# A change to a kernel

A Trainium2 kernel in raw Bass. Each change is traced through the code before it is run; then its result is given, and at the end why.

## The inputs

The reference program's inputs, by name, type and shape:

~~~text
L0_attn_x: float32 [8, 512, 128]
L0_attn_Wkqv: float32 [4, 128, 384]
L0_attn_Wm1: float32 [4, 128, 256]
L0_attn_bm1: float32 [4, 256]
L0_attn_Wm2: float32 [4, 128, 128]
L0_attn_bm2: float32 [4, 128]
L0_attn_gn_g: float32 [4, 128]
L0_attn_gn_b: float32 [4, 128]
L0_attn_Wf1: float32 [4, 128, 256]
L0_attn_bf1: float32 [4, 256]
L0_attn_Wf2: float32 [4, 256, 128]
L0_attn_bf2: float32 [4, 128]
L0_attn_ln_g: float32 [4, 128]
L0_attn_ln_b: float32 [4, 128]
L0_ffn_Wg: float32 [8, 128]
L0_ffn_We: float32 [8, 128, 128]
L0_ffn_be: float32 [8, 128]
~~~

## The kernel

This version passes the check below. Parts that the changes do not touch are left out, as marked.

~~~python
from contextlib import ExitStack
import concourse.bass as bass
from concourse import mybir
F32 = mybir.dt.float32
F32R = mybir.dt.float32r
ALU = mybir.AluOpType
ACT = mybir.ActivationFunctionType
AX = mybir.AxisListType
P = 128
EPS = 1e-5
AUG = P + 2
B1A, B1G, HALF_B1G, B2, GN_G, GN_B, BF1A, BF1B, BF2, LN_G, LN_B = range(11)
MIX, FEED, FINISH = slice(B1A, GN_G), slice(GN_G, LN_G), slice(LN_G, LN_B + 1)
def retention_moe(nc, x, Wkqv, Wm1, bm1, Wm2, bm2, gn_g, gn_b, Wf1, bf1, Wf2, bf2, ln_g, ln_b,
                  Wg, We, be, constants, out):
    NB, S, D = x.shape
    L = Wkqv.shape[0]
    E = Wg.shape[0]
    C = S // P
    ITEMS = NB * L
    CHUNKS = NB * C
    CE = C * E
    HALF = E // 2
    BATCH = NB // 2
    RC = BATCH * C
    assert D == P and C == 4 and ITEMS == CHUNKS and RC * E == P
    ctx = ExitStack()
    with ctx:
        def sb(name, *shape, dtype=F32):
            return ctx.enter_context(nc.sbuf_tensor(name, list(shape), dtype))
        def bank(name):
            return ctx.enter_context(nc.psum_tensor(name, [P, 512], F32))
        def sem(name):
            return ctx.enter_context(nc.semaphore(name))
        const = sb("const", P, 2 * P + C + E * E)
        ident, causal = const[:, 0:P], const[:, P:2 * P]
        row_norm = const[:, 2 * P:2 * P + C]
        norms = row_norm.rearrange("p (b c) -> p b c", b=2)
        earlier = const[:, 2 * P + C:]
# ... lines 40 to 43 left out
        wm2_raw = sb("wm2_raw", P, L, D)
        wf1_raw = sb("wf1_raw", P, L, 2 * D)
        wf2_raw = sb("wf2_raw", P, L, 2, D)
        kqv_t = sb("kqv_t", P, 2, 3 * D)
# ... lines 48 to 57 left out
        a_w = sb("a_w", P, D)
        b_w = sb("b_w", P, 2, 2 * D, dtype=F32R)
        w2_w = sb("w2_w", P, D)
        ln_w = sb("ln_w", P, 2, D)
        f1_w = sb("f1_w", P, 2, 2 * D, dtype=F32R)
        f2_w = sb("f2_w", P, 2, D)
        mix_p = sb("mix_p", P, 4)
        feed_p = sb("feed_p", P, 5)
        finish_p = sb("finish_p", P, 2)
# ... lines 67 to 73 left out
        den = sb("den", P, 3, 2, 2)
        o_tok = sb("o_tok", P, C, D)
        ot = sb("ot", P, 2, S, dtype=F32R)
        tanh_g = sb("tanh_g", P, S)
        a_in = sb("a_in", P, S)
        gated = sb("gated", P, S)
# ... lines 80 to 94 left out
        zt = sb("zt", P, S)
        z_tok = sb("z_tok", P, C, D)
        ln_stats = sb("ln_stats", P, C, 6)
        ln_mv = sb("ln_mv", P, C, 2)
        ln_var = sb("ln_var", P, C)
        ln_rstd = sb("ln_rstd", P, C)
# ... lines 101 to 122 left out
        sum_one = sb("sum_one", P, D)
        X1, X2, Y1, Y2, Z1, Z2 = (bank(b) for b in ("X1", "X2", "Y1", "Y2", "Z1", "Z2"))
        O = ctx.enter_context(nc.psum_tensor("O", [P, 2, 512], F32))
        X3, M1 = O[:, 0, :], O[:, 1, :]
        o_sums = O[:, :, 0:2 * AUG].rearrange("p b (c a) -> p b c a", c=2)
        def several(kind, names):
            return [kind(name) for name in names.split()]
        consts_in, kqv_in, wm1_in, w_in, rows_in, gate_in, experts_in, be_in, bc_in, ones_set = several(
            sem, "consts_in kqv_in wm1_in w_in rows_in gate_in experts_in be_in bc_in ones_set")
        turned, turned_set, folded, folded_set, params_t, params_set, gate_t, gate_set, expert_t, expert_rounded, expert_set = several(
            sem, "turned turned_set folded folded_set params_t params_set gate_t gate_set expert_t expert_rounded expert_set")
# ... lines 134 to 143 left out
        gt_set, past_one, past_two, past_set, scores_set = several(sem, "gt_set past_one past_two past_set scores_set")
        den_one, den_set, inv_set, o_set = several(sem, "den_one den_set inv_set o_set")
        ot_done, ot_set, gate_done, a_done, tanh_set, a_set, gated_set, mixed_set, mixed_done = several(
            sem, "ot_done ot_set gate_done a_done tanh_set a_set gated_set mixed_set mixed_done")
        gn_stats, gn_aggr, gn_means, gn_mean, gn_dev, gn_parts, gn_var, gn_veps, gn_rstd, gn_scale, gn_coef = several(
            sem, "gn_stats gn_aggr gn_means gn_mean gn_dev gn_parts gn_var gn_veps gn_rstd gn_scale gn_coef")
        gn_done, y_set, f1a_done, f1b_done, gelu_a, gelu_b, f2_done, z_set = several(
            sem, "gn_done y_set f1a_done f1b_done gelu_a gelu_b f2_done z_set")
        z_turned, ln_stats_set, ln_aggr, ln_veps, ln_rs, norm_set, h_turned, ht_set, scaled_set, ha_set = several(
            sem, "z_turned ln_stats_set ln_aggr ln_veps ln_rs norm_set h_turned ht_set scaled_set ha_set")
        a_loaded, mix_loaded, feed_loaded, finish_loaded = several(
            sem, "a_loaded mix_loaded feed_loaded finish_loaded")
        result_set = sem("result_set")
        z_tok_set, ln_off_set, weights_set, b_rounded, b_set, f1_rounded, f1_set, ot_parts, y_rounded, y_rest, chunk_rounded = several(
            sem, "z_tok_set ln_off_set weights_set b_rounded b_set f1_rounded f1_set ot_parts y_rounded y_rest chunk_rounded")
        class Item:
            def __init__(self, n, layer, count):
                self.n, self.k, self.layer, self.layers, self.count = n, n % NB, layer, layer + 1, count
            last = property(lambda self: self.count(self.n))
            now = property(lambda self: self.count(self.n + 1))
            next = property(lambda self: self.count(self.n + 1 + NB))
        def slots(eng, numbers, slot, turn=None):
            counts = {}
            def count(items):
                if items not in counts:
                    counts[items] = items if turn is None else eng.snap(NB * turn + items)
                return counts[items]
            def at(j):
                if turn is None and not 0 <= j < ITEMS:
                    return None
                return Item(j, j // NB if turn is None else turn + j // NB, count)
            for n in numbers:
                slot(n, at)
        def full_slots(eng, slot):
            with eng.Fori(0, L - 1) as turn:
                slots(eng, range(3, 3 + NB), slot, turn)
            slots(eng, range(ITEMS - NB + 3, ITEMS + 3), slot)
        def last_layer(item):
            return isinstance(item.layer, int) and item.layer == L - 1
        block = ctx.enter_context(nc.Block())
        @block.sync
        def _(sp):
# ... lines 186 to 200 left out
            sp.dma_start(wm2_raw[:, :, :], Wm2.rearrange("l p n -> p l n")).then_inc(w_in, 16)
            sp.dma_start(wf1_raw[:, :, :], Wf1.rearrange("l p n -> p l n")).then_inc(w_in, 16)
            sp.dma_start(wf2_raw[:, :, :, :], Wf2.rearrange("l (h p) n -> p l h n", h=2)).then_inc(w_in, 16)
            sp.wait_ge(ones_set, 1)
            for j in range(P // E):
                sp.dma_start(expert_b[E * j:E * j + E, j % C], be).then_inc(be_in, 16)
# ... lines 207 to 213 left out
        def _(pe):
            def product(dst, weights, moving):
                pe.matmul(dst, weights(0), moving(0), start=True, stop=False)
                pe.matmul(dst, weights(1), moving(0), start=False, stop=False)
                return pe.matmul(dst, weights(0), moving(1), start=False, stop=True)
            def turn_kqv(l):
                if l >= 2:
                    pe.wait_ge(turned_set, l - 1)
                for j in range(3):
                    mm = pe.transpose((X1, X2)[l % 2][:, j * D:(j + 1) * D], kqv_raw[:, l, j * D:(j + 1) * D], ident)
                mm.then_inc(turned, 1)
            def fold(l):
                pe.wait_ge(turned_set, l + 1)
                if l >= 2:
                    pe.wait_ge(folded_set, l - 1)
                bank, w = (X3, M1)[l % 2], kqv_t[:, l % 2]
                pe.matmul(bank[:, 0:D], w[:, D:2 * D], w[:, 0:D], start=True, stop=True)
                pe.matmul(bank[:, D:3 * D], w[:, 2 * D:], wm1_raw[:, l, :], start=True, stop=True).then_inc(folded, 1)
            def take_in(k):
                pe.wait_ge(ha_set, k + 1)
                if k >= 2:
                    pe.wait_ge(xnt_set, k - 1)
                for c in range(C):
                    mm = pe.transpose((Y1, Y2)[k % 2][:, c * P:(c + 1) * P], ha[:, k, c, 0:D], ident)
                mm.then_inc(h_turned, 1)
            def ask_gate(k):
                pe.wait_ge(xnt_set, k + 1)
                batch, j = divmod(k, BATCH)
                for c in range(C):
                    mm = pe.matmul((Z1, Z2)[batch][:, (j * C + c) * E:(j * C + c + 1) * E],
                                   xnt[:, k * C + c, :], gate_w[:, :], start=True, stop=True)
                if j == BATCH - 1:
                    mm.then_inc(logits_done, 1)
            def route_biases(batch, slot_before):
                pe.wait_ge(gt_set, slot_before + 1)
# ... lines 249 to 253 left out
                pe.transpose(X1[:, 0:P], route[:, batch * RC:(batch + 1) * RC, :].rearrange("p c e -> p (c e)"),
                             ident).then_inc(route_turned, 1)
                pe.wait_ge(route_t_set, batch + 1)
                if not batch:
# ... lines 258 to 271 left out
            pe.wait_ge(gate_in, 16)
            pe.transpose(Z2[:, 0:E], gate_rows[:, :], ident[0:E, 0:E]).then_inc(gate_t, 1)
            take_in(0)
            turn_kqv(2)
            fold(1)
            take_in(1)
            pe.wait_ge(gate_set, 1)
            ask_gate(0)
            turn_kqv(3)
            fold(2)
            take_in(2)
            ask_gate(1)
            fold(3)
            take_in(3)
            ask_gate(2)
            pe.wait_ge(rows_in, 16 * 10)
            pe.transpose(Z2[:, 0:10 * L], rows[:, :], ident[0:10 * L, 0:10 * L]).then_inc(params_t, 1)
            take_in(4)
            ask_gate(3)
            pe.wait_ge(params_set, 1)
            for k in range(5, NB):
                take_in(k)
                ask_gate(k - 1)
            pe.wait_ge(experts_in, 16)
            pe.wait_ge(folded_set, L)
            for e in range(E):
                mm = pe.transpose((X3, M1)[e // HALF][:, e % HALF * D:(e % HALF + 1) * D], expert_rows[:, e, :], ident)
            mm.then_inc(expert_t, 1)
            ask_gate(NB - 1)
            pe.wait_ge(expert_set, 1)
            def slot(n, at):
                mine, mixing, feeding, finishing = at(n), at(n - 1), at(n - 2), at(n - 3)
                if mine:
                    k = mine.k
                    if k == 0:
                        pe.wait_ge(a_loaded, mine.layers)
                    pe.wait_ge(ht_set, mine.now)
                    if finishing:
                        pe.wait_ge(prod_a, finishing.now)
                    pe.matmul(X1[:, :], a_w[:, :], ht[:, k, :], start=True, stop=True).then_inc(g_done, 1)
                if mine:
                    pe.wait_ge(ha_set, mine.now)
                    if finishing:
                        pe.wait_ge(prod_b, finishing.now)
                    for c in range(C - 1):
                        mm = pe.matmul(X2[:, c * AUG:c * AUG + D + 1], ha[:, k, c, 0:D], ha[:, k, c, 0:D + 1],
                                       start=True, stop=True)
                    mm.then_inc(gram_done, 1)
                if mixing:
                    pe.wait_ge(o_set, mixing.now)
                    for c in range(C):
                        mm = pe.transpose(Y2[:, c * P:(c + 1) * P], o_tok[:, c, :], ident)
                    mm.then_inc(ot_done, 1)
                if mine:
                    pe.wait_ge(gt_set, mine.now)
                    for c in range(C):
                        mm = pe.matmul(X3[:, c * P:(c + 1) * P], ht[:, k, c * P:(c + 1) * P], gt[:, c * P:(c + 1) * P],
                                       start=True, stop=True)
                    mm.then_inc(scores_done, 1)
                if feeding:
                    pe.wait_ge(chunk_set, feeding.now)
                    if not mine:
                        pe.wait_ge(prod_a, finishing.now)
                    product(X1[:, :], lambda part: chunk_t[:, feeding.k % 2, part, :],
                            lambda part: expert_w[:, part, 0:HALF * D]).then_inc(experts_a, 1)
                if mixing:
                    if mixing.k == 0:
                        pe.wait_ge(mix_loaded, mixing.layers)
                        pe.wait_ge(b_set, mixing.layers)
                    pe.wait_ge(ot_parts, mixing.now)
                    product(Y2[:, :], lambda part: b_w[:, part, D:], lambda part: ot[:, part, :]).then_inc(gate_done, 1)
                    if feeding:
                        pe.wait_ge(gn_done, feeding.now)
                    product(Y1[:, :], lambda part: b_w[:, part, 0:D], lambda part: ot[:, part, :]).then_inc(a_done, 1)
                if feeding:
                    if mine:
                        pe.wait_ge(past_set, mine.now)
                    else:
                        pe.wait_ge(prod_b, finishing.now)
                    product(X2[:, :], lambda part: chunk_t[:, feeding.k % 2, part, :],
                            lambda part: expert_w[:, part, HALF * D:]).then_inc(experts_b, 1)
                    if feeding.k == 0:
                        pe.wait_ge(feed_loaded, feeding.layers)
                        pe.wait_ge(f1_set, feeding.layers)
                    pe.wait_ge(y_rounded, feeding.now)
                    rounded, rest = y_parts[:, 0, :], y_parts[:, 1, :]
                    pe.matmul(Z2[:, :], f1_w[:, 0, D:], rounded, start=True, stop=False)
                    pe.matmul(Z2[:, :], f1_w[:, 1, D:], rounded, start=False, stop=False)
                    if finishing:
                        pe.wait_ge(z_tok_set, finishing.now)
                    pe.matmul(Z1[:, :], f1_w[:, 0, 0:D], rounded, start=True, stop=False)
                    pe.matmul(Z1[:, :], f1_w[:, 1, 0:D], rounded, start=False, stop=False)
                    pe.wait_ge(y_rest, feeding.now)
                    pe.matmul(Z2[:, :], f1_w[:, 0, D:], rest, start=False, stop=True).then_inc(f1b_done, 1)
                    pe.matmul(Z1[:, :], f1_w[:, 0, 0:D], rest, start=False, stop=True).then_inc(f1a_done, 1)
                if mixing:
                    pe.wait_ge(mixed_set, mixing.now)
                    pe.matmul(Y1[:, :], w2_w[:, :], mixed[:, :], start=True, stop=True).then_inc(mixed_done, 1)
                if feeding:
                    pe.wait_ge(gelu_b, feeding.now)
                    pe.matmul(Z2[:, :], f2_w[:, 1, :], gelu[:, 1, :], start=True, stop=False)
                    pe.wait_ge(gelu_a, feeding.now)
                    pe.matmul(Z2[:, :], f2_w[:, 0, :], gelu[:, 0, :], start=False, stop=True).then_inc(f2_done, 1)
                if finishing and not last_layer(finishing):
                    pe.wait_ge(norm_set, finishing.now)
                    for c in range(C):
                        mm = pe.transpose(Z1[:, c * P:(c + 1) * P], norm[:, c, :], ident)
                    mm.then_inc(h_turned, 1)
                if mixing:
                    pe.wait_ge(gn_means, mixing.now)
                    pe.matmul(Y2[:, 0:1], mean_of[:, :], gn_m[:, :], start=True, stop=True).then_inc(gn_mean, 1)
                if mine:
                    pe.wait_ge(past_set, mine.now)
                    pe.wait_ge(scores_set, mine.now)
                    for c in range(C):
                        dst = o_sums[:, c // 2, c % 2, 0:D + 1]
                        mm = pe.matmul(dst, scores[:, c * P:(c + 1) * P], ha[:, k, c, 0:D + 1],
                                       start=True, stop=(c == 0))
                        if c:
                            mm = pe.matmul(dst, gt[:, c * P:(c + 1) * P], past[:, c - 1, 0:D + 1],
                                           start=False, stop=True)
                    mm.then_inc(o_done, 1)
                if mixing:
                    pe.wait_ge(gn_parts, mixing.now)
                    pe.matmul(Y2[:, 0:1], mean_of[:, :], gn_p[:, :], start=True, stop=True).then_inc(gn_var, 1)
                if feeding:
                    if finishing and not last_layer(finishing):
                        pe.wait_ge(ht_set, finishing.next)
                    pe.wait_ge(z_set, feeding.now)
                    for c in range(C):
                        mm = pe.transpose(Z1[:, c * P:(c + 1) * P], zt[:, c * P:(c + 1) * P], ident)
                    mm.then_inc(z_turned, 1)
            slots(pe, [0, 1], slot)
            route_biases(0, 1)
# ... lines 406 to 409 left out
        def _(act):
            def set_kqv(l):
                act.wait_ge(turned, l + 1)
                if l >= 2:
                    act.wait_ge(folded, l - 1)
                act.copy(kqv_t[:, l % 2], (X1, X2)[l % 2][:, 0:3 * D]).then_inc(turned_set, 1)
            def set_folded(l):
                bank = (X3, M1)[l % 2]
                act.wait_ge(folded, l + 1)
                act.mul(a_all[:, l, :], bank[:, 0:D], float(D) ** -0.5)
                act.copy(b_all[:, l, :], bank[:, D:3 * D]).then_inc(folded_set, 1)
            def set_xnt(k):
                bank = (Y1, Y2)[k % 2]
                act.wait_ge(h_turned, k + 1)
                act.copy(ht[:, k, :], bank[:, :]).then_inc(ht_set, 1)
                act.copy(xnt[:, k * C:(k + 1) * C, :].rearrange("p c t -> p (c t)"), bank[:, :]).then_inc(xnt_set, 1)
            def exponents(batch):
                act.wait_ge(less_top, batch + 1)
                act.activation(expo[:, :, :], expo[:, :, :], ACT.Exp).then_inc(expo_set, 1)
            def turn_route(batch):
                act.wait_ge(route_turned, batch + 1)
                if batch:
                    act.wait_ge(bias_done, batch * BATCH)
                act.copy(route_t[:, :], X1[:, 0:P]).then_inc(route_t_set, 1)
            def load_a(item):
                act.wait_ge(g_done, item.last)
                act.copy(a_w[:, :], a_all[:, item.layer, :]).then_inc(a_loaded, 1)
            def load_mix(item):
                if item.n:
                    act.wait_ge(gn_parts, item.last)
                act.copy(b_w[:, 0, :], b_all[:, item.layer, :]).then_inc(b_rounded, 1)
                act.mul(w2_w[:, :], wm2_raw[:, item.layer, :], 0.5)
                act.copy(mix_p[:, :], params[:, MIX, item.layer]).then_inc(mix_loaded, 1)
            def load_feed(item):
                if item.n:
                    act.wait_ge(z_set, item.last)
                act.copy(f1_w[:, 0, :], wf1_raw[:, item.layer, :]).then_inc(f1_rounded, 1)
                act.copy(f2_w[:, :, :], wf2_raw[:, item.layer, :, :])
                act.copy(feed_p[:, :], params[:, FEED, item.layer]).then_inc(feed_loaded, 1)
            def slot(n, at):
                mine, mixing, feeding, finishing = at(n), at(n - 1), at(n - 2), at(n - 3)
                if finishing:
                    act.wait_ge(z_turned, finishing.now)
                    if finishing.n:
                        act.wait_ge(norm_set, finishing.last)
                    act.copy(z_tok[:, :, :].rearrange("p c d -> p (c d)"), Z1[:, :]).then_inc(z_tok_set, 1)
                if mine:
                    act.wait_ge(g_done, mine.now)
                    act.copy(gt[:, :], X1[:, :]).then_inc(gt_set, 1)
                following = at(n + 1)
                if following and following.k == 0:
                    load_a(following)
                if mixing:
                    act.wait_ge(ot_done, mixing.now)
                    act.copy(ot[:, 0, :], Y2[:, :]).then_inc(ot_set, 1)
                if feeding:
                    act.wait_ge(gn_coef, feeding.now)
                    act.activation(gn_out[:, :], Y1[:, :], ACT.Identity, bias=gn_c[:, 0:1],
                                   scale=gn_s[:, 0:1]).then_inc(gn_done, 1)
                if mixing:
                    if mixing.k == 0:
                        act.wait_ge(mix_loaded, mixing.layers)
                    act.wait_ge(gate_done, mixing.now)
                    act.activation(tanh_g[:, :], Y2[:, :], ACT.Tanh, bias=mix_p[:, 2:3], scale=0.5).then_inc(tanh_set, 1)
                if feeding:
                    act.wait_ge(y_set, feeding.now)
                    if finishing:
                        act.wait_ge(f1a_done, finishing.now)
                    act.copy(y_parts[:, 0, :], y[:, feeding.k % 2, :]).then_inc(y_rounded, 1)
                if mixing:
                    act.wait_ge(a_done, mixing.now)
                    act.activation(a_in[:, :], Y1[:, :], ACT.Identity, bias=mix_p[:, 0:1]).then_inc(a_set, 1)
                if feeding:
                    act.wait_ge(f1b_done, feeding.now)
                    act.activation(gelu[:, 1, :], Z2[:, :], ACT.Gelu, bias=feed_p[:, 3:4]).then_inc(gelu_b, 1)
                    act.wait_ge(f1a_done, feeding.now)
                    act.activation(gelu[:, 0, :], Z1[:, :], ACT.Gelu, bias=feed_p[:, 2:3]).then_inc(gelu_a, 1)
                if finishing:
                    act.wait_ge(ln_off_set, finishing.now)
                    if finishing.n:
                        act.wait_ge(scaled_set, finishing.last)
                    for c in range(C):
                        last = act.activation(norm[:, c, :], z_tok[:, c, :], ACT.Identity, bias=ln_off[:, c:c + 1],
                                              scale=ln_rstd[:, c:c + 1])
                    last.then_inc(norm_set, 1)
                if mixing:
                    if n == 1:
                        act.wait_ge(route_set, 1)
                    if finishing:
                        act.wait_ge(experts_b, finishing.now)
                        act.wait_ge(prod_b, finishing.now)
                    act.copy(chunk_t[:, mixing.k % 2, 0, :], xnt[:, mixing.last, :]).then_inc(chunk_rounded, 1)
                    act.copy(chunk_r[:, mixing.k % 2, :], route[:, mixing.last, :]).then_inc(weights_set, 1)
                if finishing and not last_layer(finishing):
                    k = finishing.k
                    if k == 0:
                        act.wait_ge(finish_loaded, finishing.layers)
                    act.wait_ge(h_turned, finishing.next)
                    act.activation(ht[:, k, :], Z1[:, :], ACT.Identity, bias=finish_p[:, 1:2],
                                   scale=finish_p[:, 0:1]).then_inc(ht_set, 1)
                if mine and mine.k == 0:
                    load_mix(mine)
                if mixing and mixing.k == 0:
                    load_feed(mixing)
                if feeding and feeding.k == 0:
                    if feeding.n:
                        act.wait_ge(ha_set, feeding.count(feeding.n + NB))
                        act.wait_ge(ht_set, feeding.count(feeding.n + NB))
                    act.copy(ln_w[:, :, :], ln_bc[:, :, feeding.layer, :])
                    act.copy(finish_p[:, :], params[:, FINISH, feeding.layer]).then_inc(finish_loaded, 1)
            set_kqv(0)
            set_kqv(1)
# ... lines 522 to 543 left out
            for h, half in enumerate((X3, M1)):
                last = act.copy(expert_w[:, 0, h * HALF * D:(h + 1) * HALF * D], half[:, :])
            last.then_inc(expert_rounded, 1)
            act.wait_ge(folded_set, L)
            act.wait_ge(params_set, 1)
# ... lines 549 to 560 left out
        def _(dve):
            dve.memset(ha[:, :, :, D:], 1.0)
            dve.memset(mean_of[:, :], 1.0 / P)
            dve.memset(minus_half[:, :], -0.5)
            dve.memset(expert_b[:, :, :], 0.0).then_inc(ones_set, 1)
            def read_in(k):
                dve.wait_ge(x_loaded[k], 16)
                for c in range(C):
                    last = dve.bn_stats(in_st[:, k, c, :], x_in[:, k, c, :])
                last.then_inc(in_stats, 1)
                dve.wait_ge(in_stats, k + 1)
                for c in range(C):
                    last = dve.bn_aggr(in_mv[:, k, c, :], in_st[:, k, c, :])
                last.then_inc(in_aggr, 1)
                dve.wait_ge(in_aggr, k + 1)
                dve.tensor_scalar(in_v[:, k, :], in_mv[:, k, :, 1], EPS, None, ALU.add).then_inc(in_var, 1)
            def normalise_in(k):
                dve.wait_ge(in_rstd, k + 1)
                for c in range(C):
                    last = dve.tensor_scalar(ha[:, k, c, 0:D], x_in[:, k, c, :], in_mv[:, k, c, 0:1],
                                             in_r[:, k, c:c + 1], ALU.subtract, ALU.mult)
                last.then_inc(ha_set, 1)
            def route_batch(batch):
                one = (P, RC, E)
# ... lines 585 to 597 left out
                dve.tensor_tensor(expo[:, :, :], logits[:, :, :], top[:, :].unsqueeze(2).to_broadcast(one),
                                  ALU.subtract).then_inc(less_top, 1)
                dve.tensor_tensor(beats[:, :, :, :], theirs, own, ALU.is_gt).then_inc(beats_set, 1)
                dve.wait_ge(ties_set, nth)
# ... lines 602 to 621 left out
            def add_biases(batch):
                for j in range(BATCH):
                    k = batch * BATCH + j
                    dve.wait_ge(bias_done, k + 1)
                    flat = x_in[:, k].rearrange("p c d -> p (c d)")
                    dve.tensor_tensor(flat, (X1, X2)[j % 2][:, :], flat, ALU.add).then_inc(bias_set, 1)
            def weigh(which, bank, done, chunk):
                dve.wait_ge(done, chunk.now)
                experts = slice(which * HALF, (which + 1) * HALF)
                weights = chunk_r[:, chunk.k % 2, experts].unsqueeze(2).to_broadcast((P, HALF, D))
                dve.tensor_tensor(prod[:, experts, :], bank.rearrange("p (e d) -> p e d", e=HALF), weights,
                                  ALU.mult).then_inc((prod_a, prod_b)[which], 1)
            def slot(n, at):
                mine, mixing, feeding, finishing = at(n), at(n - 1), at(n - 2), at(n - 3)
                if mixing:
                    dve.wait_ge(o_done, mixing.now)
                    dve.tensor_tensor(den[:, 0], o_sums[:, :, :, D], norms, ALU.max).then_inc(den_one, 1)
                if feeding:
                    dve.wait_ge(gn_var, feeding.now)
                    dve.tensor_scalar(gn_v[:, :], Y2[:, 0:1], EPS, None, ALU.add).then_inc(gn_veps, 1)
                if mixing:
                    dve.wait_ge(den_one, mixing.now)
                    dve.scalar_tensor_tensor(den[:, 1], o_sums[:, :, :, D], -1.0, den[:, 0],
                                             ALU.mult, ALU.max).then_inc(den_set, 1)
                    dve.wait_ge(den_set, mixing.now)
                    dve.reciprocal(den[:, 2], den[:, 1]).then_inc(inv_set, 1)
                    dve.wait_ge(inv_set, mixing.now)
                    dve.tensor_tensor(o_tok[:, :, :].rearrange("p (b c) d -> p b c d", b=2), o_sums[:, :, :, 0:D],
                                      den[:, 2].unsqueeze(3).to_broadcast((P, 2, 2, D)), ALU.mult).then_inc(o_set, 1)
                if feeding:
                    if feeding.k == 0:
                        dve.wait_ge(feed_loaded, feeding.layers)
                    dve.wait_ge(gn_rstd, feeding.now)
                    dve.tensor_tensor(gn_s[:, :], gn_r[:, :], feed_p[:, 0:1], ALU.mult).then_inc(gn_scale, 1)
                    dve.wait_ge(gn_scale, feeding.now)
                    dve.scalar_tensor_tensor(gn_c[:, :], gn_b2[:, :], gn_s[:, 0:1], feed_p[:, 1:2],
                                             ALU.mult, ALU.add).then_inc(gn_coef, 1)
                if mixing:
                    dve.wait_ge(ot_set, mixing.now)
                    dve.tensor_tensor(ot[:, 1, :], Y2[:, :], ot[:, 0, :].bitcast(F32), ALU.subtract).then_inc(ot_parts, 1)
                    if mixing.k == 0:
                        dve.wait_ge(b_rounded, mixing.layers)
                        dve.tensor_tensor(b_w[:, 1, :], b_all[:, mixing.layer, :], b_w[:, 0, :].bitcast(F32),
                                          ALU.subtract).then_inc(b_set, 1)
                if feeding:
                    k = feeding.k
                    dve.wait_ge(gn_done, feeding.now)
                    dve.tensor_tensor(y[:, k % 2, :], gn_out[:, :], ht[:, k, :], ALU.add).then_inc(y_set, 1)
                if feeding and feeding.k == 0:
                    dve.wait_ge(f1_rounded, feeding.layers)
                    dve.tensor_tensor(f1_w[:, 1, :], wf1_raw[:, feeding.layer, :], f1_w[:, 0, :].bitcast(F32),
                                      ALU.subtract).then_inc(f1_set, 1)
                if mine:
                    dve.wait_ge(gram_done, mine.now)
                    dve.tensor_copy(past[:, 0, 0:D + 1], X2[:, 0:D + 1]).then_inc(past_one, 1)
                    dve.wait_ge(past_one, mine.now)
                    dve.tensor_tensor(past[:, 1, 0:D + 1], past[:, 0, 0:D + 1], X2[:, AUG:AUG + D + 1],
                                      ALU.add).then_inc(past_two, 1)
                    dve.wait_ge(past_two, mine.now)
                    dve.tensor_tensor(past[:, 2, 0:D + 1], past[:, 1, 0:D + 1], X2[:, 2 * AUG:2 * AUG + D + 1],
                                      ALU.add).then_inc(past_set, 1)
                if finishing:
                    dve.wait_ge(z_tok_set, finishing.now)
                    for c in range(C):
                        last = dve.bn_stats(ln_stats[:, c, :], z_tok[:, c, :])
                    last.then_inc(ln_stats_set, 1)
                if mine:
                    dve.wait_ge(scores_done, mine.now)
                    dve.tensor_tensor(scores[:, :].rearrange("p (c i) -> p c i", c=C),
                                      X3.rearrange("p (c i) -> p c i", c=C),
                                      causal.unsqueeze(1).to_broadcast((P, C, P)), ALU.mult).then_inc(scores_set, 1)
                if finishing:
                    dve.wait_ge(ones_set, 1)
                    dve.wait_ge(ln_stats_set, finishing.now)
                    for c in range(C):
                        last = dve.bn_aggr(ln_mv[:, c, :], ln_stats[:, c, :])
                    last.then_inc(ln_aggr, 1)
                if mixing:
                    if mixing.k == 0:
                        dve.wait_ge(mix_loaded, mixing.layers)
                    dve.wait_ge(a_set, mixing.now)
                    dve.scalar_tensor_tensor(gated[:, :], Y2[:, :], mix_p[:, 1:2], a_in[:, :],
                                             ALU.add, ALU.mult).then_inc(gated_set, 1)
                if finishing:
                    dve.wait_ge(ln_aggr, finishing.now)
                    dve.tensor_scalar(ln_var[:, :], ln_mv[:, :, 1], EPS, None, ALU.add).then_inc(ln_veps, 1)
                if mixing:
                    dve.wait_ge(gated_set, mixing.now)
                    dve.scalar_tensor_tensor(mixed[:, :], tanh_g[:, :], 1.0, gated[:, :],
                                             ALU.add, ALU.mult).then_inc(mixed_set, 1)
                if finishing:
                    dve.wait_ge(ln_rs, finishing.now)
                    dve.scalar_tensor_tensor(ln_off[:, :], ln_mv[:, :, 0], -1.0, ln_rstd[:, :],
                                             ALU.mult, ALU.mult).then_inc(ln_off_set, 1)
                if mixing:
                    dve.wait_ge(mixed_done, mixing.now)
                    dve.bn_stats(gn_st[:, :], Y1[:, :]).then_inc(gn_stats, 1)
                if feeding:
                    if finishing:
                        dve.wait_ge(four_set, finishing.now)
                    dve.wait_ge(weights_set, feeding.now)
                    weigh(0, X1, experts_a, feeding)
                if mixing:
                    dve.wait_ge(ones_set, 1)
                    dve.wait_ge(gn_stats, mixing.now)
                    dve.bn_aggr(gn_mv[:, :], gn_st[:, :]).then_inc(gn_aggr, 1)
                    dve.wait_ge(gn_aggr, mixing.now)
                    dve.tensor_tensor(gn_m[:, :], gn_mv[:, 0:1], mix_p[:, 3:4], ALU.add).then_inc(gn_means, 1)
                if feeding:
                    weigh(1, X2, experts_b, feeding)
                if finishing:
                    x_chunk = x_in[:, :, :, :].rearrange("p k c d -> p (k c) d")[:, finishing.last, :]
                    dve.wait_ge(one_set, finishing.now)
                    dve.tensor_tensor(x_chunk, x_chunk, sum_one[:, :], ALU.add).then_inc(x_added, 1)
                if feeding:
                    dve.wait_ge(f2_done, feeding.now)
                    dve.scalar_tensor_tensor(zt[:, :], Z2[:, :], feed_p[:, 4:5], y[:, feeding.k % 2, :],
                                             ALU.add, ALU.add).then_inc(z_set, 1)
                if mixing:
                    dve.wait_ge(gn_mean, mixing.now)
                    dve.wait_ge(gn_means, mixing.now)
                    dve.tensor_scalar(gn_d[:, :], Y2[:, 0:1], -1.0, gn_m[:, 0:1], ALU.mult, ALU.add).then_inc(gn_dev, 1)
                    dve.tensor_scalar(gn_b2[:, :], Y2[:, 0:1], -1.0, mix_p[:, 3:4], ALU.mult, ALU.add)
                    dve.wait_ge(gn_dev, mixing.now)
                    dve.scalar_tensor_tensor(gn_p[:, :], gn_d[:, :], gn_d[:, 0:1], gn_mv[:, 1:2],
                                             ALU.mult, ALU.add).then_inc(gn_parts, 1)
                    dve.wait_ge(chunk_rounded, mixing.now)
                    parts = chunk_t[:, mixing.k % 2]
                    dve.tensor_tensor(parts[:, 1, :], xnt[:, mixing.last, :], parts[:, 0, :].bitcast(F32),
                                      ALU.subtract).then_inc(chunk_set, 1)
                if finishing and last_layer(finishing):
                    k = finishing.k
                    dve.wait_ge(ha_set, finishing.next)
# ... lines 755 to 762 left out
            for h, half in enumerate((X3, M1)):
                cols = slice(h * HALF * D, (h + 1) * HALF * D)
                last = dve.tensor_tensor(expert_w[:, 1, cols], half[:, :], expert_w[:, 0, cols].bitcast(F32), ALU.subtract)
            last.then_inc(expert_set, 1)
            slots(dve, [0], slot)
            route_batch(0)
# ... lines 769 to 776 left out
        def _(pool):
            def slot(n, at):
# ... lines 779 to 788 left out
                if finishing:
                    pool.wait_ge(two_set, finishing.now)
                    if finishing.n:
                        pool.wait_ge(x_added, finishing.last)
                    pool.tensor_tensor(sum_one[:, :], sum_two[:, 0, :], sum_two[:, 1, :], ALU.add).then_inc(one_set, 1)
                if feeding:
                    pool.wait_ge(y_rounded, feeding.now)
                    pool.tensor_tensor(y_parts[:, 1, :], y[:, feeding.k % 2, :], y_parts[:, 0, :].bitcast(F32),
                                       ALU.subtract).then_inc(y_rest, 1)
                if finishing:
                    k = finishing.k
                    pool.wait_ge(ln_veps, finishing.now)
                    pool.tensor_tensor(ln_rstd[:, :], ln_var[:, :], minus_half[:, :], ALU.pow).then_inc(ln_rs, 1)
                    if k == 0:
                        pool.wait_ge(finish_loaded, finishing.layers)
                    pool.wait_ge(norm_set, finishing.now)
                    weights = [ln_w[:, j, :].unsqueeze(1).to_broadcast((P, C, D)) for j in range(2)]
                    pool.tensor_tensor(scaled[:, :, :], norm[:, :, :], weights[0], ALU.mult).then_inc(scaled_set, 1)
                    pool.wait_ge(scaled_set, finishing.now)
                    pool.tensor_tensor(ha[:, k, :, 0:D], scaled[:, :, :], weights[1], ALU.add).then_inc(ha_set, 1)
            pool.wait_ge(ones_set, 1)
            for k in range(NB):
                pool.wait_ge(in_var, k + 1)
# ... lines 812 to 814 left out
_INS = ['x', 'Wkqv', 'Wm1', 'bm1', 'Wm2', 'bm2', 'gn_g', 'gn_b', 'Wf1', 'bf1', 'Wf2', 'bf2', 'ln_g', 'ln_b']
_NAMES = [f"L0_attn_{name}" for name in _INS] + ['L0_ffn_Wg', 'L0_ffn_We', 'L0_ffn_be']
def _constants(tokens, experts):
    import numpy as np
    rank = np.arange(P)
    norm = 1 + np.sqrt(np.arange(tokens, dtype=np.float32))
    earlier = np.tril(np.ones((experts, experts)), -1).reshape(1, -1)
    return np.concatenate([np.eye(P), rank[:, None] <= rank[None, :], norm.reshape(-1, P).T,
                           np.repeat(earlier, P, 0)], 1).astype(np.float32)
def kernel(**inputs):
# ... lines 825 to 831 left out
    for name in _NAMES:
        a = _np.ascontiguousarray(inputs[name])
        arrays[f"in_{name}_dram"] = a
        args.append(nc.dram_tensor(f"in_{name}_dram", a.shape, _mybir.dt.from_np(a.dtype), kind="ExternalInput").ap())
    consts = _constants(x.shape[1], gate.shape[0])
    arrays["constants_dram"] = consts
    args.append(nc.dram_tensor("constants_dram", consts.shape, F32, kind="ExternalInput").ap())
    args.append(nc.dram_tensor("out_0_dram", x.shape, F32, kind="ExternalOutput").ap())
# ... lines 840 to 843 left out
~~~

## The check

Each version is built for the chip and then run in the instruction-level simulator with its race detector on. The run must end, and the outputs must be finite and agree with the reference within bounds. A version can fail by a data race, a semaphore race, a deadlock, NaN or inf, wrong values, a read of memory that it has not written, or a refusal by the build. The simulator fills memory that was never written with NaN and refuses most reads of bytes that still belong to an earlier tile.

## Change 1, to the kernel above

~~~diff
--- before.py
+++ after.py
@@ -309,6 +309,11 @@
                     if finishing:
                         pe.wait_ge(prod_a, finishing.now)
                     pe.matmul(X1[:, :], a_w[:, :], ht[:, k, :], start=True, stop=True).then_inc(g_done, 1)
+                if mixing:
+                    pe.wait_ge(o_set, mixing.now)
+                    for c in range(C):
+                        mm = pe.transpose(Y2[:, c * P:(c + 1) * P], o_tok[:, c, :], ident)
+                    mm.then_inc(ot_done, 1)
                 if mine:
                     pe.wait_ge(ha_set, mine.now)
                     if finishing:
@@ -317,12 +322,6 @@
                         mm = pe.matmul(X2[:, c * AUG:c * AUG + D + 1], ha[:, k, c, 0:D], ha[:, k, c, 0:D + 1],
                                        start=True, stop=True)
                     mm.then_inc(gram_done, 1)
-                if mixing:
-                    pe.wait_ge(o_set, mixing.now)
-                    for c in range(C):
-                        mm = pe.transpose(Y2[:, c * P:(c + 1) * P], o_tok[:, c, :], ident)
-                    mm.then_inc(ot_done, 1)
-                if mine:
                     pe.wait_ge(gt_set, mine.now)
                     for c in range(C):
                         mm = pe.matmul(X3[:, c * P:(c + 1) * P], ht[:, k, c * P:(c + 1) * P], gt[:, c * P:(c + 1) * P],
@@ -339,10 +338,10 @@
                         pe.wait_ge(mix_loaded, mixing.layers)
                         pe.wait_ge(b_set, mixing.layers)
                     pe.wait_ge(ot_parts, mixing.now)
-                    product(Y2[:, :], lambda part: b_w[:, part, D:], lambda part: ot[:, part, :]).then_inc(gate_done, 1)
                     if feeding:
                         pe.wait_ge(gn_done, feeding.now)
                     product(Y1[:, :], lambda part: b_w[:, part, 0:D], lambda part: ot[:, part, :]).then_inc(a_done, 1)
+                    product(Y2[:, :], lambda part: b_w[:, part, D:], lambda part: ot[:, part, :]).then_inc(gate_done, 1)
                 if feeding:
                     if mine:
                         pe.wait_ge(past_set, mine.now)
@@ -466,19 +465,18 @@
                     act.wait_ge(gn_coef, feeding.now)
                     act.activation(gn_out[:, :], Y1[:, :], ACT.Identity, bias=gn_c[:, 0:1],
                                    scale=gn_s[:, 0:1]).then_inc(gn_done, 1)
-                if mixing:
-                    if mixing.k == 0:
-                        act.wait_ge(mix_loaded, mixing.layers)
-                    act.wait_ge(gate_done, mixing.now)
-                    act.activation(tanh_g[:, :], Y2[:, :], ACT.Tanh, bias=mix_p[:, 2:3], scale=0.5).then_inc(tanh_set, 1)
                 if feeding:
                     act.wait_ge(y_set, feeding.now)
                     if finishing:
                         act.wait_ge(f1a_done, finishing.now)
                     act.copy(y_parts[:, 0, :], y[:, feeding.k % 2, :]).then_inc(y_rounded, 1)
                 if mixing:
+                    if mixing.k == 0:
+                        act.wait_ge(mix_loaded, mixing.layers)
                     act.wait_ge(a_done, mixing.now)
                     act.activation(a_in[:, :], Y1[:, :], ACT.Identity, bias=mix_p[:, 0:1]).then_inc(a_set, 1)
+                    act.wait_ge(gate_done, mixing.now)
+                    act.activation(tanh_g[:, :], Y2[:, :], ACT.Tanh, bias=mix_p[:, 2:3], scale=0.5).then_inc(tanh_set, 1)
                 if feeding:
                     act.wait_ge(f1b_done, feeding.now)
                     act.activation(gelu[:, 1, :], Z2[:, :], ACT.Gelu, bias=feed_p[:, 3:4]).then_inc(gelu_b, 1)
@@ -656,6 +654,11 @@
                     dve.wait_ge(gn_scale, feeding.now)
                     dve.scalar_tensor_tensor(gn_c[:, :], gn_b2[:, :], gn_s[:, 0:1], feed_p[:, 1:2],
                                              ALU.mult, ALU.add).then_inc(gn_coef, 1)
+                if finishing:
+                    dve.wait_ge(z_tok_set, finishing.now)
+                    for c in range(C):
+                        last = dve.bn_stats(ln_stats[:, c, :], z_tok[:, c, :])
+                    last.then_inc(ln_stats_set, 1)
                 if mixing:
                     dve.wait_ge(ot_set, mixing.now)
                     dve.tensor_tensor(ot[:, 1, :], Y2[:, :], ot[:, 0, :].bitcast(F32), ALU.subtract).then_inc(ot_parts, 1)
@@ -667,10 +670,6 @@
                     k = feeding.k
                     dve.wait_ge(gn_done, feeding.now)
                     dve.tensor_tensor(y[:, k % 2, :], gn_out[:, :], ht[:, k, :], ALU.add).then_inc(y_set, 1)
-                if feeding and feeding.k == 0:
-                    dve.wait_ge(f1_rounded, feeding.layers)
-                    dve.tensor_tensor(f1_w[:, 1, :], wf1_raw[:, feeding.layer, :], f1_w[:, 0, :].bitcast(F32),
-                                      ALU.subtract).then_inc(f1_set, 1)
                 if mine:
                     dve.wait_ge(gram_done, mine.now)
                     dve.tensor_copy(past[:, 0, 0:D + 1], X2[:, 0:D + 1]).then_inc(past_one, 1)
@@ -681,31 +680,32 @@
                     dve.tensor_tensor(past[:, 2, 0:D + 1], past[:, 1, 0:D + 1], X2[:, 2 * AUG:2 * AUG + D + 1],
                                       ALU.add).then_inc(past_set, 1)
                 if finishing:
-                    dve.wait_ge(z_tok_set, finishing.now)
+                    dve.wait_ge(ones_set, 1)
+                    dve.wait_ge(ln_stats_set, finishing.now)
                     for c in range(C):
-                        last = dve.bn_stats(ln_stats[:, c, :], z_tok[:, c, :])
-                    last.then_inc(ln_stats_set, 1)
+                        last = dve.bn_aggr(ln_mv[:, c, :], ln_stats[:, c, :])
+                    last.then_inc(ln_aggr, 1)
+                if feeding and feeding.k == 0:
+                    dve.wait_ge(f1_rounded, feeding.layers)
+                    dve.tensor_tensor(f1_w[:, 1, :], wf1_raw[:, feeding.layer, :], f1_w[:, 0, :].bitcast(F32),
+                                      ALU.subtract).then_inc(f1_set, 1)
                 if mine:
                     dve.wait_ge(scores_done, mine.now)
                     dve.tensor_tensor(scores[:, :].rearrange("p (c i) -> p c i", c=C),
                                       X3.rearrange("p (c i) -> p c i", c=C),
                                       causal.unsqueeze(1).to_broadcast((P, C, P)), ALU.mult).then_inc(scores_set, 1)
-                if finishing:
-                    dve.wait_ge(ones_set, 1)
-                    dve.wait_ge(ln_stats_set, finishing.now)
-                    for c in range(C):
-                        last = dve.bn_aggr(ln_mv[:, c, :], ln_stats[:, c, :])
-                    last.then_inc(ln_aggr, 1)
                 if mixing:
                     if mixing.k == 0:
                         dve.wait_ge(mix_loaded, mixing.layers)
                     dve.wait_ge(a_set, mixing.now)
+                    dve.wait_ge(gate_done, mixing.now)
                     dve.scalar_tensor_tensor(gated[:, :], Y2[:, :], mix_p[:, 1:2], a_in[:, :],
                                              ALU.add, ALU.mult).then_inc(gated_set, 1)
                 if finishing:
                     dve.wait_ge(ln_aggr, finishing.now)
                     dve.tensor_scalar(ln_var[:, :], ln_mv[:, :, 1], EPS, None, ALU.add).then_inc(ln_veps, 1)
                 if mixing:
+                    dve.wait_ge(tanh_set, mixing.now)
                     dve.wait_ge(gated_set, mixing.now)
                     dve.scalar_tensor_tensor(mixed[:, :], tanh_g[:, :], 1.0, gated[:, :],
                                              ALU.add, ALU.mult).then_inc(mixed_set, 1)
~~~

### Trace

1. The diff, hunk by hunk.
- PE: the `o_tok` transposes into Y2 (`ot_done`) move ahead of the gram matmuls into X2. The gram and scores blocks merge under one `if mine`.
- PE: the Y1 product (`a_done`) now precedes the Y2 product (`gate_done`).
- ACT: the tanh read of Y2 (`tanh_set`) moves from before `y_rounded` to after `a_in` (`a_set`). The `mix_loaded` wait moves ahead of `a_in`.
- DVE: `bn_stats` on `z_tok` moves before `ot_parts`, and `bn_aggr` moves to after `past_set`. The `f1_set` subtraction also moves after that.
- DVE: `gated` gains a wait on `gate_done`, and `mixed` gains a wait on `tanh_set`.

2. Can the earlier transposes stall PE? They need `o_set` for item n-1. DVE makes it from `o_done`, issued by PE in slot n-1, and from its own `den` steps. In slot 1, `o_set >= 1` needs `o_done` 1 from slot 0. None of these DVE steps waits for `gram_done` of item n. `past_one` waits for `gram_done`, but stands later on DVE. No cycle arises.

3. Is Y2 free for the transposes? The last readers of Y2 for item n-2 are `gn_d`, `gn_b2` and `gn_v`. `gn_v` is issued on DVE before the multiply that sets `o_set` for item n-1, and the DVE queue is strict FIFO. The pipeline gap is covered by the chain `den_one`, `den_set`, `inv_set` between them. The transposes cannot overtake the read.

4. Gram and scores: `ha_set`, `prod_b` and `gt_set` waits remain. For n = 0 there is no `mixing` or `finishing`, so the order is gram then scores. For the drain slots `mine` is None and both blocks vanish together, as before.

5. Do the swapped products deadlock? The Y1 product waits for `gn_done` of `feeding`. ACT sets it right after `ot_set`, once `gn_coef` arrives, and DVE issues `gn_coef` before `ot_parts`. The Y2 product follows in queue order and retains `ot_parts`, `mix_loaded` and `b_set`, so the `ot` data in Y2 has already been read. ACT then waits `y_set`, which DVE makes after `gn_done`, then `a_done`, then `gate_done`. This matches PE's new order.

6. DVE `bn_stats` waits `z_tok_set` for `finishing`. ACT makes that first in the slot from `z_turned`, issued by PE in the previous slot. At slot 3 the count is 1. `ln_stats` and `ln_mv` were last read by DVE instructions followed by waits on `ln_aggr` and `ln_off_set`-dependent work in the previous item: `norm_set` of the last item needs `ln_off_set`, and ACT waits `norm_set` before the new `z_tok`. The overwrites are closed by that chain.

7. Moved `f1_set`: PE needs it only after `past_set` and experts_b. DVE now gives `past_set` first, then `bn_aggr`, then `f1_set`. `f1_rounded` comes from `load_feed` in the previous slot. PE's scores are already issued. No wait is circular, and `f1_w[:, 1]` is still written before its PE reader.

8. Are tanh and gated ordered on Y2? ACT now issues `act.activation(a_in[:, :], Y1...).then_inc(a_set, 1)`, then waits `gate_done`, then reads `Y2[:, :]` for tanh. DVE waits `a_set` and `gate_done`, then reads `Y2[:, :]` in `gated`. For n = 1, `a_set = 1` and `gate_done = 1` release both readers. `a_set` comes from the instruction ahead of tanh, so it says nothing about tanh. The DVE wait on `tanh_set` stands after `gated`, protecting `tanh_g` only.

9. Before the change tanh preceded `a_in` on ACT's FIFO, so `a_set` covered tanh's read before `gated` began. That edge is gone. Both engines read all 512 columns of one bank on all quadrants. The Trainium skill's PSUM page counts ScalarE-read against VectorE-read on one bank and quadrant as a `PSUM_COLLISION`, with wrong data for the readers. Nothing else orders the pair: `gated` needs no tanh output, and tanh needs no DVE output made after `a_set`. The conflict recurs in middle and last items.

10. Two of the remaining Y1 and Y2 writers: the w2 product waits `mixed_set`, which now includes `tanh_set` and `gated_set`. The `gn_mean` matmul waits `gn_means`, later still. Those PE writes are safe. `mixed` reads `tanh_g` after `tanh_set`, so its data is complete. Operand memories and shapes are unchanged.

11. No hang and no stale SBUF value follows from the printed lines. Unprinted parts of `slot` do not alter the printed order between `a_set`, tanh and `gated`. The one fault is the unordered ACT and DVE access to bank Y2, first met in slot 1. The forecast is a reported PSUM bank conflict; the doubt is whether the detector counts two reads.

Verdict before the run: it fails with a data race (chance of passing: 22 in 100).

### Result

The version failed with a data race.

~~~text
PsumBankConflict: PSUM bank conflict (core 0): DVE READ(Y2) and the earlier Activation READ(Y2) both use PSUM bank 3, partitions 0-31, and nothing orders them: the earlier instruction is Activation instruction #44 and engine DVE is only synchronized with Activation instructions through #43.
Prior Instruction I-1523 : ACT Activation wait:S[gate_done]>=1 out=[dt.float32@tanh_g_set:[[512, 128], [1, 512]]] in=[dt.float32@Y2_set:[[512, 128], [1, 512]], dt.float32@mix_p_set+2:[[4, 128], [1, 1]], 0.5, 0] func=ActivationFunctionType.Tanh  update:S[tanh_set]++1
Current Instruction I-2409 : DVE TensorScalarPtr wait:S[gate_done]>=1 out=[dt.float32@gated_set:[[512, 128], [1, 512]]] in=[dt.float32@Y2_set:[[512, 128], [1, 512]], dt.float32@mix_p_set+1:[[4, 128], [1, 1]], dt.float32@a_in_set:[[512, 128], [1, 512]]] op0=AluOpType.add reverse0=False op1=AluOpType.mult reverse1=False apply_transpose=False is_tensor_scalar_addr=False is_scalar_tensor_tensor=True is_tensor_tensor_scan=False negate_second_output=False  update:S[gated_set]++1
~~~

## Trying a fix

Steps 8 and 9 found this fault. In the message, Activation instruction #44 is I-1523, the tanh read of `Y2`; #43 fits the `a_in` activation that sets `a_set`. I-2409 is `gated`, whose own wait on `gate_done` orders it only after the PE product.

~~~diff
--- before.py
+++ after.py
@@ -699,5 +699,5 @@
                         dve.wait_ge(mix_loaded, mixing.layers)
                     dve.wait_ge(a_set, mixing.now)
-                    dve.wait_ge(gate_done, mixing.now)
+                    dve.wait_ge(tanh_set, mixing.now)
                     dve.scalar_tensor_tensor(gated[:, :], Y2[:, :], mix_p[:, 1:2], a_in[:, :],
                                              ALU.add, ALU.mult).then_inc(gated_set, 1)
~~~

`tanh_set` completes after the tanh read, and tanh itself waited for `gate_done`, so `gated` follows both the read and the PE product. Tanh needs `a_done`, `gate_done` and `y_set`, none of which waits for `gated`, so no cycle arises. The later `tanh_set` wait is merely redundant. The remaining risk is a hidden fault in the moved DVE and PE blocks; their waits appear to cover the shared buffers. Chance of passing: 92 in 100.

The patched version passed the check.

The run confirms that `dve.wait_ge(tanh_set, mixing.now)` before `gated` clears the reported conflict and that no other fault shows in the check; the patched version was not run on a chip. The patch cures the fault and keeps the change's reordering. It gives up the overlap of tanh with `gated`, which shared Y2 forbids. Putting tanh back ahead of `a_in` on ACT would also order them, but undoes part of the change.

## Why change 1 failed

The deciding rule comes from the message and the Trainium skill's PSUM page: two engines may not use one PSUM bank and 32-partition quadrant unordered, reads against reads included. Before the change, tanh stood ahead of `a_in` in ACT's queue, so the wait on `a_set` covered both.

A chip would be exposed too: by that page, overlapping ScalarE and VectorE reads raise `PSUM_COLLISION` and mostly return wrong data. Whether these two overlap on a chip was not run.

The trace in hindsight. Steps 8 and 9 decided it. Step 8 is false in "protecting `tanh_g` only": through `mixed_set` that wait also places tanh's read of Y2 before the later `gn_mean` write, as step 10 uses it. Step 3 is loose in placing `den_one` "between them": its instruction stands before `gn_v`, and only the wait on it, with the `den_set` and `inv_set` instructions, lies between `gn_v` and the multiply, which still closes the step. The result settles step 11's doubt: the detector counts two reads. The patched version bears out step 11 in "The one fault", as far as the check reaches. Step 9's "recurs in middle and last items" was not seen in a run, since the failing one reports only its first conflict.

To carry over. When a PSUM read moves behind the instruction whose semaphore another engine waits on, check that the other engine's access to the same bank and quadrant is still ordered before or after the moved read, even if both only read.
